# Two graph-attention layers, a residual update and a two-layer graph convolution

A Trainium2 kernel in raw Bass, and a series of changes to it. Each change is traced through the code, then its result is given.

The kernel gives each engine one hand-ordered stream inside `nc.Block()`, and named semaphores alone order the streams. TensorE forms edge counts, attention sums and weight products in the eight PSUM banks. Activation copies PSUM results to SBUF, and in the last layers it writes the high parts `yhi`, while Vector subtracts to obtain the low parts `ylo`. Sync moves weights and the output rows, and GpSimd prepares constants and adds the identity to `wux` and `wux2`. A runtime flag `is_wide` selects `messages(ct32, y32)` or `messages(ctr, yhi)` on Activation, and many SBUF buffers share bytes whose reuse is ordered by waits.

## The inputs

The reference program's inputs, by name, type and shape:

~~~text
x: float32 [1250, 768]
src: int32 [40000]
dst: int32 [40000]
L0_gnn_norm_g: float32 [768]
L0_gnn_norm_b: float32 [768]
L0_gnn_W1: float32 [768, 768]
L0_gnn_a_src1: float32 [4, 192]
L0_gnn_a_dst1: float32 [4, 192]
L0_gnn_b1: float32 [768]
L0_gnn_W2: float32 [768, 192]
L0_gnn_a_src2: float32 [2, 96]
L0_gnn_a_dst2: float32 [2, 96]
L0_gnn_b2: float32 [192]
L0_gnn_Wu: float32 [960, 768]
L0_gnn_bu: float32 [768]
L1_gnn_W1: float32 [768, 768]
L1_gnn_b1: float32 [768]
L1_gnn_W2: float32 [768, 768]
L1_gnn_b2: float32 [768]
~~~

## The kernel

This version passes the check below. Parts that the changes do not touch are left out, as marked.

~~~python
import numpy as np
from contextlib import ExitStack
import concourse.bass as bass
from concourse import mybir
F32, BF16 = mybir.dt.float32, mybir.dt.bfloat16
F16, F32R = mybir.dt.float16, mybir.dt.float32r
I32, U32, U16, I16 = mybir.dt.int32, mybir.dt.uint32, mybir.dt.uint16, mybir.dt.int16
ALU, ACT, AX = mybir.AluOpType, mybir.ActivationFunctionType, mybir.AxisListType
P = 128
N, E, D = 1250, 40000, 768
T = -(-N // P)
NP = T * P
NR = N - (T - 1) * P
KD = D // P
H1, C1 = 4, 192
H2, C2 = 2, 96
O2 = H2 * C2
HC = 96
NJ = D // HC
GW = C1 + 2
W = 32
NW = NP // W
WPT = P // W
WC = T * W
CH = -(-E // P)
UC = 2
USHIFT = UC.bit_length() - 1
PR = UC // 2
assert T * NP < 2 ** 15
UN = -(-CH // UC)
EC = 320
assert UN * UC <= EC
EG = -(-CH // P)
RING = 4
UW = 4
assert WPT * UW % RING == 0
HALF = D // 2
YA = 8
GA = 4
NYB = 3
EXACT = 4096
EPS = 1e-5
SLOPE = 0.2
NA = 6
EARLY = 2
LATE = 4
AHEAD = 5
PIECES = [(0, 512), (512, 1024), (1024, NP)]
VLO = 64
VR = VLO + H1 * T
SRC1 = 3 * H1
SRC2 = SRC1 + 6
BIG = 1e6
HUGE = 3e38
FAR = 1e30
X2 = 5
LAG = 2
A_BANKS = [(2, 3, 4), (6, 7, 4), (0, 1, 5), (2, 3, 4), (6, 7, 0), (1, 5, 2)]
B_BANKS = [(0, 1, 2), (3, 4, 5), (6, 7, 0), (1, 2, 3), (4, 5, 6), (7, 0, 1)]
H_RING = (3, 4, 6, 7)
F_RING = (2, 3, 4, 5)
assert T % 2 == 0 and PIECES[2][0] == YA * P
def build(nc, t_in, out):
    ctx = ExitStack()
    with ctx:
        base = -(-nc.sbuf_base // 64) * 64
        def at(name, shape, dt, offset):
            return nc.alloc_sbuf_tensor_at(name, shape, dt, offset=base + offset)
        R_X = 0
        R_CT = R_X + T * D * 4
        R_MASK = R_CT + T * NP * 2
        R_SPARE = R_MASK + T * NP * 2
        R_G = R_MASK + T * D * 4
        R_BIG = R_G + T * H1 * (C1 + 1) * 4
        R_WP = R_BIG + T * NP * 4
        R_T1 = R_WP + KD * H1 * GW * 4
        R_SM = R_T1 + 15616
        END = nc.sbuf_usable_end - base
# ... lines 79 to 131 left out
        wp = at("wp", [P, KD, H1, GW], F32, R_WP)
        wux2 = at("wux2", [P, KD, D], F32, R_WP)
        wuo = at("wuo", [P, H2, D], F32, R_WP)
        b2b = at("b2b", [P, O2], F32, R_T1 + 7776)
        a2b = at("a2b", [P, 2, O2], F32, R_T1 + 8544)
        ssB_a = at("ssB_a", [P, H1 - 1, NP], F32, R_WP)
        ssB_d = at("ssB_d", [P, NP], F32, R_G)
        scrap1 = at("scrap1", [P, NP], BF16, R_WP + 15360)
        scrap1b = at("scrap1b", [P, NP], BF16, R_T1 + 7680)
        scrap2b = at("scrap2b", [P, NP], BF16, R_G + 14400)
        uRow = at("uRow", [VR, P], F32R, R_T1 + 12800)
        uLine = at("uLine", [2 * T, P], F32, R_T1 + 12800)
        o2T = at("o2T", [P, 2, H2, P], F32, R_WP + 9472)
        gw1hi_b = at("gw1hi_b", [P, KD - GA, D], F32R, R_WP + 11520)
        gw2 = at("gw2", [P, KD, D], F32, R_WP)
        gw2lo = at("gw2lo", [P, KD, D], F32R, R_WP)
        ohs_abc = at("ohs_abc", [P, 3, PR, P, 2], BF16, R_T1)
        xohs = at("xohs", [P, 2, PR, P, 2], BF16, R_T1 + 3072)
        ohd_ab = at("ohd_ab", [P, 2, PR, WC, 2], BF16, R_T1 + 5120)
        xohd = at("xohd", [P, 2, PR, WC, 2], BF16, R_T1 + 10240)
        ohd_d = at("ohd_d", [P, PR, WC, 2], BF16, R_MASK + (T - 1) * NP * 2)
        vkey1 = at("vkey1", [P, WC, 2], I16, R_T1 + 7680)
        vkey2 = at("vkey2", [P, WC, 2], I16, R_T1 + 8960)
        vkey3 = at("vkey3", [P, WC, 2], I16, R_T1 + 1536)
        sRow = at("sRow", [VR, P], F32R, R_T1 + 12288)
        h2x = at("h2x", [P, T, H2, C2 + 1], F32, R_T1)
# ... lines 158 to 209 left out
        ps = ctx.enter_context(nc.psum_tensor("ps", [P, 8, 512], F32))
        def sem(name):
            return ctx.enter_context(nc.semaphore(name))
# ... lines 213 to 244 left out
        svec_hi = sem("svec_hi")
        tp_ps, tp_out = sem("tp_ps"), sem("tp_out")
        cp_ps, cp_deg = sem("cp_ps"), sem("cp_deg")
        dn_ps = sem("dn_ps")
        dn_out, x_added = sem("dn_out"), sem("x_added")
        att_pre, att_exp, att_ready, att_used = sem("att_pre"), sem("att_exp"), sem("att_ready"), sem("att_used")
        vec_ready, row_ps, row_out = sem("vec_ready"), sem("row_ps"), sem("row_out")
        bc_ps, bc_out, mx_done = sem("bc_ps"), sem("bc_out"), sem("mx_done")
        acc_ps, acc_out = sem("acc_ps"), sem("acc_out")
        terms_ready, sums_out = sem("terms_ready"), sem("sums_out")
        stage2_done = sem("stage2_done")
        o2t_ps, o2t_out, o_ps, o_out = sem("o2t_ps"), sem("o2t_out"), sem("o_ps"), sem("o_out")
        xv_ready, xsd_ready, x1_ready = sem("xv_ready"), sem("xsd_ready"), sem("x1_ready")
        zhi_out, zlo_out = sem("zhi_out"), sem("zlo_out")
        a_ps, ahi_out, alo_out = sem("a_ps"), sem("ahi_out"), sem("alo_out")
        b_ps, bhi_out, blo_out = sem("b_ps"), sem("bhi_out"), sem("blo_out")
        ones_row = sem("ones_row")
        deg_ready, sq_ready, dinv_ready = sem("deg_ready"), sem("sq_ready"), sem("dinv_ready")
        dmax_ready, dmax_ps, wide_ready = sem("dmax_ready"), sem("dmax_ps"), sem("wide_ready")
        ct32_ready = sem("ct32_ready")
        h_ps, h_pre, h_relu, h_out, hlo_out = sem("h_ps"), sem("h_pre"), sem("h_relu"), sem("h_out"), sem("hlo_out")
        gw1_hi, gw1_lo, gw2_hi, gw2_lo = sem("gw1_hi"), sem("gw1_lo"), sem("gw2_hi"), sem("gw2_lo")
        f_ps, f_out, fv_ready, fsd_ready, f_ready = sem("f_ps"), sem("f_out"), sem("fv_ready"), sem("fsd_ready"), sem("f_ready")
        stored = [sem(f"stored{k}") for k in range(NYB)]
        u_dram = nc.dram_tensor("u_dram", (H1, 2 * NP), F32).ap()
        u_written, u_in = sem("u_written"), sem("u_in")
        def chain(eng, own):
            count = [0]
            def step(ins):
                count[0] += 1
                ins.then_inc(own, 1)
                eng.wait_ge(own, count[0])
            return step
        def window_range(eng, w, *which):
            lim = {0: (0, NW * UN - 1), 1: (1, NW * UN), 2: (0, UN - UW - 1)}
            return [nc.values_load(rngrow[0:1, bass.ds(4 * w + k, 1)], engines=(eng.engine,), min_val=lim[k][0],
                                   max_val=lim[k][1], skip_runtime_bounds_check_because="clamped when the ranges are made")
                    for k in which]
        def ring_src(slot):
            return ohs_abc[:, slot, :, :, :] if slot < 3 else ohs_d[:, :, :, :]
        def ring_dst(slot):
            return ohd_ab[:, slot, :, :, :] if slot < 2 else ohd_c[:, :, :, :] if slot == 2 else ohd_d[:, :, :, :]
        def ylo(q, c0, c1):
            return ylo_a[:, q, c0:c1] if q < YA else ylo_b[:, q - YA, c0:c1]
        def gw1hi(c, c0, c1):
            return gw1hi_a[:, c, c0:c1] if c < GA else gw1hi_b[:, c - GA, c0:c1]
        def u_pieces(hp):
            return SRC1 if hp == 0 else SRC2 + 6 + 6 * (hp - H1)
        def src_row(hp):
            return ([ssB_a[:, h, :] for h in range(H1 - 1)] + [ssB_b[:, :], ssB_c[:, :], ssB_d[:, :]])[hp]
        def acc_bank(hp, b):
            return (0, 1, 2, 3, 4, 6, 7)[(5 * hp + b) % 7] if hp < H1 else b
        def att_place(n):
            return (n + NA - EARLY) % NA
        def a_place(f, k):
            c0, c1 = PIECES[k]
            first = 256 if (f, k) == (1, 2) else 0
            return ps[:, A_BANKS[f][k], first:first + c1 - c0]
        def b_place(f, k):
            c0, c1 = PIECES[k]
            return ps[:, B_BANKS[f][k], 0:c1 - c0]
        def freed(banks, n, bank):
            before = [m for m in range(n) if banks[m // 3][m % 3] == bank]
            return before[-1] + 1 if before else 0
        def lo_rows(k, f):
            c0, c1 = PIECES[k]
            a0, a1 = c0 // P, c1 // P
            return (ylo_a[:, a0:a1] if a0 < YA else ylo_b[:, a0 - YA:a1 - YA])[:, :, f * P:(f + 1) * P]
        def xt_bank(q, k):
            return (0, 7)[k] if q in (X2, X2 + 1) else 2 + k
        def xu_bank(q, k):
            return (0, 7)[k] if q == X2 else k
        def wide_counts(eng):
            eng.wait_ge(wide_ready, 1)
            return nc.values_load(wide[0:1, 0:1], engines=(eng.engine,), min_val=0, max_val=1,
                                  skip_runtime_bounds_check_because="the result of a comparison")
        block = ctx.enter_context(nc.Block())
        @block.sync
        def _(sp):
            for k in range(2):
                sp.dma_start(w1[:, :, k * HALF:(k + 1) * HALF], t_in["L0_gnn_W1"][:, k * HALF:(k + 1) * HALF].rearrange("(k p) n -> p k n", p=P)).then_inc(w1_in[k], 16)
            for k, nm in enumerate(("L0_gnn_norm_g", "L0_gnn_norm_b")):
                sp.dma_start(grows[k * KD:(k + 1) * KD, :], t_in[nm].rearrange("(k p) -> k p", p=P)).then_inc(vecs_in, 16)
            for k, nm in enumerate(("L0_gnn_a_src1", "L0_gnn_a_dst1")):
                sp.dma_start(arows[k * NJ:(k + 1) * NJ, :], t_in[nm].rearrange("h (j p) -> (h j) p", p=HC)).then_inc(vecs_in, 16)
            sp.dma_start(arows[2 * NJ:3 * NJ, :], t_in["L0_gnn_b1"].rearrange("(j p) -> j p", p=HC)).then_inc(vecs_in, 16)
            sp.wait_ge(pad_set, 1)
            full = E // P - (EG - 1) * P
            for k, a in enumerate((t_in["src"], t_in["dst"])):
                sp.dma_start(edges[:, 0:EG - 1, k, :], a[0:(EG - 1) * P * P].rearrange("(g r e) -> r g e", g=EG - 1, e=P)).then_inc(edges_in, 16)
                sp.dma_start(edges[0:full, EG - 1, k, :], a[(EG - 1) * P * P:(EG - 1) * P * P + full * P].rearrange("(r e) -> r e", e=P)).then_inc(edges_in, 16)
                sp.dma_start(edges[full:full + 1, EG - 1, k, 0:E % P], a[E - E % P:E].rearrange("(r e) -> r e", r=1)).then_inc(edges_in, 16)
            sp.dma_start(w2x[:, :, 0:C1], t_in["L0_gnn_W2"].rearrange("(j p) n -> p j n", p=HC)).then_inc(w2_in, 16)
            xin = t_in["x"]
            sp.dma_start(xs[:, 0:T - 1, :], xin[0:(T - 1) * P, :].rearrange("(t p) n -> p t n", p=P)).then_inc(x_in, 16)
            sp.wait_ge(pad_set, 2)
            sp.dma_start(xs[0:NR, T - 1, :], xin[(T - 1) * P:N, :]).then_inc(x_in, 16)
            sp.dma_start(wux[:, :, :], t_in["L0_gnn_Wu"][0:D, :].rearrange("(k p) n -> p k n", p=P)).then_inc(wux_in, 16)
            sp.wait_ge(rng_ready, 1)
            sp.dma_start(rngrow[0:1, :], rngi[:, :]).then_inc(rng_row_in, 16)
            for hp in range(1, H1):
                sp.wait_ge(row_out, 2 + hp)
                sp.dma_start(u_dram[hp, :].rearrange("(r p) -> r p", p=P), uLine[:, :]).then_inc(u_written, 16)
                sp.wait_ge(u_written, 16 * hp)
                if hp > 1:
                    sp.wait_ge(att_pre, T * (hp - 1))
                sp.dma_start(uB[:, hp % 2, :, :].rearrange("p a n -> p (a n)"), u_dram[hp:hp + 1, :].to_broadcast([P, 2 * NP])).then_inc(u_in, 16)
                if hp == 1:
                    sp.wait_ge(mx_done, H1 * T)
                    sp.dma_start(b2b[:, :], t_in["L0_gnn_b2"].rearrange("(a n) -> a n", a=1).to_broadcast([P, O2])).then_inc(l2_in, 16)
                    for k, nm in enumerate(("L0_gnn_a_src2", "L0_gnn_a_dst2")):
                        sp.dma_start(a2b[:, k, :], t_in[nm].rearrange("(a h) c -> a (h c)", a=1).to_broadcast([P, O2])).then_inc(l2_in, 16)
                    sp.dma_start(wux2[:, :, :], t_in["L0_gnn_Wu"][0:D, :].rearrange("(k p) n -> p k n", p=P)).then_inc(wux2_in, 16)
            sp.wait_ge(row_out, 2 + H1 + H2)
            sp.dma_start(u_dram[0, :].rearrange("(r p) -> r p", p=P), uLine[:, :]).then_inc(u_written, 16)
            sp.wait_ge(u_written, 16 * H1)
            sp.wait_ge(att_pre, T * H1)
            sp.dma_start(uB[:, (H1 + 1) % 2, :, :].rearrange("p a n -> p (a n)"), u_dram[0:1, :].to_broadcast([P, 2 * NP])).then_inc(u_in, 16)
            sp.wait_ge(mx_done, (H1 + H2) * T)
            sp.dma_start(gw1[:, :, :], t_in["L1_gnn_W1"].rearrange("(k p) n -> p k n", p=P)).then_inc(gw1_in, 16)
            sp.wait_ge(dn_ps, 4 * T)
            sp.dma_start(wuo[0:HC, :, :], t_in["L0_gnn_Wu"][D:D + O2, :].rearrange("(o p) n -> p o n", p=HC)).then_inc(wuo_in, 16)
            sp.dma_start(wuo[HC:HC + 1, 1, :], t_in["L0_gnn_bu"].rearrange("(a n) -> a n", a=1)).then_inc(wuo_in, 16)
            sp.wait_ge(acc_out, 5 * (H1 + H2))
            sp.dma_start(gb1b[:, :], t_in["L1_gnn_b1"].rearrange("(a n) -> a n", a=1).to_broadcast([P, D])).then_inc(gcn_in, 16)
            sp.dma_start(gb2b[:, :], t_in["L1_gnn_b2"].rearrange("(a n) -> a n", a=1).to_broadcast([P, D])).then_inc(gcn_in, 16)
            sp.wait_ge(h_ps, 2 * T)
            sp.dma_start(gw2[:, :, :], t_in["L1_gnn_W2"].rearrange("(k p) n -> p k n", p=P)).then_inc(gw2_in, 16)
            for q in range(T):
                sp.wait_ge(f_ready, q + 1)
                rows = P if q < T - 1 else NR
                sp.dma_start(out[q * P:q * P + rows, :], ybuf[0:rows, q % NYB, :]).then_inc(stored[q % NYB], 16)
            for k in range(NYB):
                sp.wait_ge(stored[k], 16 * len(range(k, T, NYB)))
        @block.gpsimd
        def _(pool):
            step = chain(pool, pool_own)
            pool.memset(edges[:, EG - 1, :, :], -1).then_inc(pad_set, 1)
            pool.wait_ge(pad_set, 1)
            pool.memset(xs[96:P, T - 1, :], 0.0).then_inc(pad_set, 1)
            pool.wait_ge(pad_set, 2)
            io = dict(allow_small_or_imprecise_dtypes=True)
            for m in (identf, identb):
                step(pool.memset(m[:, :], 0.0))
                step(pool.affine_select(out=m[:, :], in_=m[:, :], compare_op=ALU.not_equal, fill=1.0, base=0, pattern=[[-1, P]], channel_multiplier=1))
                if m is identf:
                    pool.sem_inc(ident_ready, 1)
            step(pool.memset(tri[:, :], 1.0))
            step(pool.affine_select(out=tri[:, :], in_=tri[:, :], compare_op=ALU.is_gt, fill=0.0, base=0, pattern=[[1, NW]], channel_multiplier=-1))
            step(pool.iota(chunkno[:, :], pattern=[[1, EG * P]], base=0, channel_multiplier=0, **io))
            step(pool.iota(wlim[:, :], pattern=[[W - 1, 2]], base=0, channel_multiplier=W, **io))
            step(pool.memset(ones[:, :], 1.0))
            step(pool.memset(epsc[:, :], EPS))
            step(pool.memset(farc[:, :], FAR))
            step(pool.iota(vkey[:, :, :], pattern=[[NP, T], [1, W], [0, 2]], base=0, channel_multiplier=0, **io))
            step(pool.iota(iota[:, :, :], pattern=[[1, P], [0, 2]], base=0, channel_multiplier=0, **io))
            pool.iota(wcol[:, :], pattern=[[W, NW]], base=0, channel_multiplier=0, **io).then_inc(const_a, 1)
            pool.wait_ge(const_a, 1)
            for w, table in enumerate((vkey1, vkey2, vkey3)):
                pool.iota(table[:, :, :], pattern=[[NP, T], [1, W], [0, 2]], base=W * (w + 1), channel_multiplier=0, **io).then_inc(vkeys_set, 1)
            for wu, loaded in ((wux, wux_in), (wux2, wux2_in)):
                pool.wait_ge(loaded, 16)
                for k in range(KD):
                    block_k = wu[:, k, k * P:(k + 1) * P]
                    pool.tensor_tensor(block_k, block_k, identf[:, :], ALU.add).then_inc(wu_plus, 1)
            pool.wait_ge(dn_ps, 4 * T)
            pool.memset(o2T[HC:HC + 1, :, 1, :], 1.0).then_inc(ones_row, 1)
        @block.vector
        def _(v):
            step = chain(v, v_own)
            S, Dn = edges[:, :, 0, :], edges[:, :, 1, :]
            v.wait_ge(const_a, 1)
            v.wait_ge(edges_in, 96)
            v.tensor_scalar(shi[:, :, :], S, 7, None, ALU.arith_shift_right)
            v.tensor_scalar(slo[:, :, :], S, P - 1, None, ALU.bitwise_and)
            v.tensor_reduce(dminmax[:, 0, :], Dn, AX.X, ALU.max)
            step(v.tensor_reduce(dminmax[:, 1, :], Dn.bitcast(U32), AX.X, ALU.min))
            v.scalar_tensor_tensor(shir[:, :, :], shi[:, :, :], float(NP), Dn, ALU.mult, ALU.add)
            v.tensor_copy(slor[:, :, :], slo[:, :, :])
# ... lines 424 to 462 left out
            def pair(q):
                return 2 * q + 1, min(2 * q + 3, T)
# ... lines 465 to 467 left out
            v.wait_ge(rng_row_in, 16)
            def maximum(h, q, done):
                if done > 1:
                    v.wait_ge(mx_done, done - 1)
                place = ((scrap1, scrap1b) if h < H1 else (scrap, scrap2b))[done % 2]
                v.tensor_tensor_reduce(out=place[:, 0:N], in0=src_row(h)[:, 0:N], in1=mask[:, q, 0:N], scale=1.0, scalar=-FAR,
                                       op0=ALU.subtract, op1=ALU.max, accum_out=mx[:, h % H1, q:q + 1]).then_inc(mx_done, 1)
            def one_hots(p0, src_hot, dst_hot, vk, kv, done):
                v.tensor_tensor(src_hot, iota[:, None, :, :].to_broadcast([P, PR, P, 2]), sloT[:, bass.ds(p0, PR), None, :].to_broadcast([P, PR, P, 2]), ALU.is_equal)
                v.tensor_tensor(dst_hot, vk[:, None, :, :].to_broadcast([P, PR, WC, 2]), kv[:, bass.ds(p0, PR), None, :].to_broadcast([P, PR, WC, 2]), ALU.is_equal).then_inc(done, 1)
            def window(q, r, w, limits):
                win = WPT * q + w
# ... lines 480 to 498 left out
            def tile_key(q):
                v.tensor_scalar(key[:, q % 2, :, :].rearrange("p a c -> p (a c)"), keyT[:, :, :].rearrange("p a c -> p (a c)"), wcol[:, WPT * q:WPT * q + 1], None,
                                ALU.subtract).then_inc(v_own, 1)
            def tile(q, r, behind, last, limits):
                v.wait_ge(v_own, V0 + q + 1)
# ... lines 504 to 530 left out
            def vstep(ins):
                n_own[0] += 1
                ins.then_inc(v_own, 1)
                v.wait_ge(v_own, n_own[0])
# ... lines 535 to 554 left out
            def maxima(h, q0=0, q1=T):
                v.wait_ge(bc_out, 3 * (h + 1))
                for q in range(q0, q1):
                    v.wait_ge(cp_deg, 3 * (q + 1) + 4)
                    maximum(h, q, T * h + q)
# ... lines 560 to 635 left out
            def score_terms(k):
                weights = a2b[:, k, :].rearrange("p (o n) -> p o n", o=H2)[:, None, :, :].to_broadcast([P, T, H2, C2])
                return v.tensor_tensor(terms[:, :, :, :], h2x[:, :, :, 0:C2], weights, ALU.mult)
# ... lines 639 to 641 left out
            vstep(v.tensor_copy(svec[:, 0:H2 * T], a2))
            v.tensor_tensor(svec[:, VLO:VLO + H2 * T], a2, svec[:, 0:H2 * T].bitcast(F32), ALU.subtract).then_inc(vec_ready, 1)
            v.tensor_scalar(s08[:, 0:H2, :], ssrc[:, 0:H2, :], SLOPE - 1.0, None, ALU.mult)
            score_terms(1).then_inc(terms_ready, 1)
# ... lines 646 to 655 left out
            def first_weight_low(c0, c1):
                for c in range(c0, c1):
                    v.wait_ge(gw1_hi, c + 1)
                    v.tensor_tensor(gw1lo[:, c, :], gw1[:, c, :], gw1hi(c, 0, D).bitcast(F32), ALU.subtract).then_inc(gw1_lo, 1)
            def half_stats(q, x, k):
                return v.bn_stats(stats[:, q, k, :], x[:, k * HALF:(k + 1) * HALF])
            def norm_tail(q, x, var_sem, sd_sem, dst, done):
                v.bn_aggr(mv[:, q, :], stats[:, q, :, :]).then_inc(var_sem, 1)
                v.wait_ge(sd_sem, q + 1)
                vstep(v.reciprocal(rstd[:, q:q + 1], sd[:, q:q + 1]))
                v.tensor_scalar(dst, x, mv[:, q, 0:1], rstd[:, q:q + 1], ALU.subtract, ALU.mult).then_inc(done, 1)
            v.wait_ge(att_used, (H1 + H2) * T)
            def messages(y):
                steps = n_own[0]
                def residual(q):
                    for k in range(2):
                        v.wait_ge(o_ps, 2 * q + k + 1)
                        xo = xs[:, q, k * HALF:(k + 1) * HALF]
                        v.tensor_tensor(xo, ps[:, k, 0:HALF], xo, ALU.add).then_inc(o_out, 1)
                def variance(q):
                    for k in range(2):
                        v.wait_ge(o_out, 2 * q + k + 1)
                        last = half_stats(q, xs[:, q, :], k)
                    vstep(last)
                    v.bn_aggr(mv[:, q, :], stats[:, q, :, :]).then_inc(xv_ready, 1)
                def normalised(q):
                    v.wait_ge(xsd_ready, q + 1)
                    vstep(v.reciprocal(rstd[:, q:q + 1], sd[:, q:q + 1]))
                    v.tensor_scalar(xs[:, q, :], xs[:, q, :], mv[:, q, 0:1], rstd[:, q:q + 1], ALU.subtract, ALU.mult).then_inc(x1_ready, 1)
                def message_low(q):
                    need = (3 * D * 4 // 3 * (q + 1) - 1) // (2 * NP) + 1 if q < YA else T
                    v.wait_ge(ct32_ready, need)
                    v.wait_ge(zhi_out, q + 1)
                    v.scalar_tensor_tensor(ylo(q, 0, D), xs[:, q, :], dinv[:, q:q + 1], y(q, 0, D), ALU.mult, ALU.subtract).then_inc(zlo_out, 1)
                def sums_low(f, place, hi_out, done):
                    for k in range(3):
                        v.wait_ge(hi_out, 3 * f + k + 1)
                        c0, c1 = PIECES[k]
                        v.tensor_tensor(lo_rows(k, f), place(f, k).rearrange("p (t n) -> p t n", n=P),
                                        yhi[:, c0 // P:c1 // P, f * P:(f + 1) * P].bitcast(F32), ALU.subtract).then_inc(done, 1)
                v.wait_ge(x_added, 2 * T)
                for q in range(T):
                    residual(q)
                    if q > 0:
                        normalised(q - 1)
                    variance(q)
                    if q > 0:
                        message_low(q - 1)
                normalised(T - 1)
                message_low(T - 1)
                for f in range(KD):
                    sums_low(f, a_place, ahi_out, alo_out)
                    if f == 2:
                        first_weight_low(0, KD)
# ... lines 710 to 714 left out
                def hidden_low(n):
                    q, k = n // 2, n % 2
                    v.wait_ge(h_out, n + 1)
                    v.scalar_tensor_tensor(ylo(q, k * HALF, (k + 1) * HALF), hpre[:, n % 2, :], dinv[:, q:q + 1],
                                           y(q, k * HALF, (k + 1) * HALF), ALU.mult, ALU.subtract).then_inc(hlo_out, 1)
                for n in range(2 * T):
                    q, k = n // 2, n % 2
                    v.wait_ge(h_ps, n + 1)
                    if n >= 2:
                        v.wait_ge(hlo_out, n - 1)
                    v.scalar_tensor_tensor(hpre[:, n % 2, :], ps[:, H_RING[n % 4], 0:HALF], dinv[:, q:q + 1], gb1b[:, k * HALF:(k + 1) * HALF],
                                           ALU.mult, ALU.add).then_inc(h_pre, 1)
# ... lines 727 to 729 left out
                for f in range(KD):
                    sums_low(f, b_place, bhi_out, blo_out)
                    if f == 1:
                        for c in range(KD):
                            v.wait_ge(gw2_hi, c + 1)
                            v.tensor_tensor(gw2lo[:, c, :], gw2[:, c, :], gw2hi[:, c, :].bitcast(F32), ALU.subtract).then_inc(gw2_lo, 1)
                taken, n_own[0] = n_own[0] - steps, steps
                return taken
            def wide_y(q, c0, c1):
                return y32[:, q, c0:c1]
            def narrow_y(q, c0, c1):
                return yhi[:, q, c0:c1].bitcast(F32)
# ... lines 742 to 746 left out
            for q in range(T):
                if q >= NYB:
                    v.wait_ge(stored[q % NYB], 16 * (q // NYB))
                for k in range(2):
                    v.wait_ge(f_ps, 2 * q + k + 1)
                    v.scalar_tensor_tensor(ybuf[:, q % NYB, k * HALF:(k + 1) * HALF], ps[:, F_RING[(2 * q + k) % 4], 0:HALF], dinv[:, q:q + 1],
                                           xs[:, q, k * HALF:(k + 1) * HALF], ALU.mult, ALU.add).then_inc(f_out, 1)
                    v.wait_ge(f_out, 2 * q + k + 1)
                    last = half_stats(q, ybuf[:, q % NYB, :], k)
# ... lines 756 to 758 left out
        def _(a):
            def copy(dst, src, done, **kw):
                a.activation(dst, src, ACT.Copy, **kw).then_inc(done, 1)
            for j in range(NJ):
                for k in range(2):
# ... lines 764 to 774 left out
            def deviations(q0, q1):
                a.wait_ge(var_ready, (q0 + 1) // 2 + 1)
                a.activation(sd[:, q0:q1], mv[:, q0:q1, 1:2], ACT.Sqrt, bias=epsc[:, 0:1]).then_inc(sd_ready, 1)
# ... lines 778 to 805 left out
            def x_out(i, w):
                a.wait_ge(dn_ps, 2 * T + 2 * i + w + 1)
                copy(xs[:, i, w * HALF:(w + 1) * HALF], ps[:, 2 + w, 0:HALF], x_added)
            def row_copy(k, rows):
                a.wait_ge(row_ps, k + 1)
                copy(rows[:, :], ps[0:VR, 5, 0:P], row_out)
            def source_piece(n):
                a.wait_ge(bc_ps, n + 1)
                c0, c1 = PIECES[n % 3]
                copy(src_row(n // 3)[:, c0:c1], ps[:, 4 + n % 4, 0:c1 - c0], bc_out)
            def fixed_place(q, r):
                a.activation(xh[:, r, :], xs[:, bass.ds(q, 1), :], ACT.Identity, bias=nmr[:, bass.ds(q, 1)], scale=rstd[:, bass.ds(q, 1)]).then_inc(xh_ready, 1)
            def counts_done(q, r):
                a.wait_ge(win_out, WPT * q + WPT + 2)
                copy(ct[:, :, bass.ds(q * P, P)], ctmp[:, r, :, :], ct_out)
# ... lines 821 to 854 left out
            def pieces_out(n, dsts, m0, m1):
                for m in range(m0, m1):
                    a.wait_ge(bc_ps, n + m + 1)
                    copy(dsts[m], ps[:, 6 + m % 2, 0:dsts[m].shape[1]], bc_out)
            def broadcast(k, n, rows, dsts):
                row_copy(k, rows)
                pieces_out(n, dsts, 0, len(dsts))
            def u_rows(hp):
                return [uB[:, hp % 2, j, c0:c1] for j in range(2) for c0, c1 in PIECES]
# ... lines 864 to 868 left out
            def head(hp, nxt):
                h = hp if hp < H1 else hp - H1
                for q in range(T):
# ... lines 872 to 878 left out
                            a.wait_ge(u_written, 16 * (nxt - 1))
                        copy(uLine[:, :], ps[0:2 * T, 5, 0:P], row_out)
                    if n < EARLY:
                        x_half2(X2 - 1, n)
                    if hp == H1 and q == 0:
                        x_half2(T - 2, 1)
                        a.wait_ge(row_ps, 2 + H1 + H2)
                        copy(uLine[:, :], ps[0:2 * T, 5, 0:P], row_out)
                    if hp == H1 and q in (4, 7):
                        k = (4, 7).index(q)
                        a.wait_ge(dn_ps, 2 * T + 2 * (T - 1) + k + 1)
                        copy(xs[:, T - 1, k * HALF:(k + 1) * HALF], ps[:, 6 + k, 0:HALF], x_added)
                    if hp == H1 + 1 and 1 < q < 2 + KD:
                        if q == 2:
                            a.wait_ge(gw1_in, 16)
                        copy(gw1hi(q - 2, 0, D), gw1[:, q - 2, :], gw1_hi)
            def x_transposed(q):
                if q == X2:
                    a.wait_ge(att_used, T * (H1 - 1) + T // 2)
                for k in range(2):
                    a.wait_ge(tp_ps, 2 * T + 2 * q + k + 1)
                    copy((xTd if q < X2 else xT2)[:, q % 2, 3 * k:3 * k + 3, :], ps[:, xt_bank(q, k), 0:HALF].rearrange("p (k n) -> p k n", k=3), tp_out)
            def x_half2(q, k):
                a.wait_ge(dn_ps, 2 * T + 2 * q + k + 1)
                copy(xs[:, q, k * HALF:(k + 1) * HALF], ps[:, xu_bank(q, k), 0:HALF], x_added)
            def x_out2(q):
                x_half2(q, 0)
                x_half2(q, 1)
# ... lines 907 to 941 left out
                    score_sums()
                elif q == T - 2:
                    broadcast_u(H1)
            for hp in range(H1, H1 + H2):
                head(hp, None)
            a.wait_ge(dinv_ready, 1)
            a.wait_ge(ones_row, 1)
            def messages(counts, ydst):
                def o2_transposes(q):
                    a.wait_ge(o2t_ps, q + 1)
                    if q >= 2:
                        a.wait_ge(o_ps, 2 * (q - 2) + 2)
                    copy(o2T[0:HC, q % 2, :, :], ps[0:HC, 5, 0:2 * P].rearrange("p (o n) -> p o n", o=2), o2t_out)
                def deviation(q):
                    a.wait_ge(xv_ready, q + 1)
                    a.activation(sd[:, q:q + 1], mv[:, q, 1:2], ACT.Sqrt, bias=epsc[:, 0:1]).then_inc(xsd_ready, 1)
                def count_tile(q):
                    copy(counts[:, q, :], ct[:, q, :], ct32_ready)
                def message_high(q):
                    a.wait_ge(x1_ready, q + 1)
                    copy(ydst[:, q, :], xs[:, q, :], zhi_out, scale=dinv[:, q:q + 1])
                a.wait_ge(att_used, T * (H1 + H2))
                o2_transposes(0)
                o2_transposes(1)
                count_tile(0)
                count_tile(1)
                deviation(0)
                o2_transposes(2)
                done = 2
                for q in range(T):
                    message_high(q)
                    if q + 1 < T:
                        deviation(q + 1)
                    if q + 3 < T:
                        o2_transposes(q + 3)
                    for _ in range(2 if q == 4 else 1):
                        if done < T:
                            count_tile(done)
                            done += 1
                def sums_high(f, place, sums_ps, done, last):
                    a.wait_ge(sums_ps, last)
                    for k, (c0, c1) in enumerate(PIECES):
                        if place is a_place and (f, k) == (1, 2):
                            a.wait_ge(alo_out, 3)
                        copy(yhi[:, c0 // P:c1 // P, f * P:(f + 1) * P], place(f, k).rearrange("p (t n) -> p t n", n=P), done)
                for f in range(KD):
                    sums_high(f, a_place, a_ps, ahi_out, max(3 * f + 3, 6))
                for n in range(2 * T):
                    q, k = n // 2, n % 2
                    a.wait_ge(h_pre, n + 1)
                    a.activation(hpre[:, n % 2, :], hpre[:, n % 2, :], ACT.Relu).then_inc(h_relu, 1)
                    a.wait_ge(h_relu, n + 1)
                    a.wait_ge(h_ps, 2 * q + 2)
                    copy(ydst[:, q, k * HALF:(k + 1) * HALF], hpre[:, n % 2, :], h_out, scale=dinv[:, q:q + 1])
                for f in range(KD):
                    sums_high(f, b_place, b_ps, bhi_out, 3 * f + 3)
                    if f == 1:
                        a.wait_ge(gw2_in, 16)
                        for c in range(KD):
                            copy(gw2hi[:, c, :], gw2[:, c, :], gw2_hi)
            with a.If(is_wide > 0):
                messages(ct32, y32)
            with a.Else():
                messages(ctr, yhi)
            for q in range(T):
                a.wait_ge(fv_ready, q + 1)
                a.activation(sd[:, q:q + 1], mv[:, q, 1:2], ACT.Sqrt, bias=epsc[:, 0:1]).then_inc(fsd_ready, 1)
        @block.tensor
        def _(t):
            def mm(o, lhsT, rhs, start, stop, **kw):
                return t.matmul(o, lhsT, rhs, start=start, stop=stop, **kw)
            t.sem_inc(unit_used, RING)
# ... lines 1014 to 1032 left out
            t.transpose(ps[:, 0, 0:2 * KD], grows[:, :], identf[0:2 * KD, 0:2 * KD])
            t.transpose(ps[0:HC, 1, 0:3 * NJ], arows[:, :], identf[0:3 * NJ, 0:3 * NJ]).then_inc(vec_t, 1)
            t.wait_ge(const_a, 1)
            t.wait_ge(diag_ready, 1)
# ... lines 1037 to 1043 left out
            t.wait_ge(w2_in, 16)
            def normal_transposes(q, place):
                t.wait_ge(xh_ready, q + 1)
                for k in range(2):
# ... lines 1048 to 1052 left out
            for k in range(KD):
                if k == 2:
                    t.wait_ge(keys_out, 1)
                    t.wait_ge(cnt_ready, 1)
                    mm(ps[0:NW, 4, 0:1], tri[:, :], rng[:, 3:4], True, True).then_inc(base_ps, 1)
                for hh in range(2):
                    n = 2 * k + hh
# ... lines 1060 to 1075 left out
            def edge_window(q, w, limits):
# ... lines 1077 to 1089 left out
                with t.Fori(first, end) as n:
# ... lines 1091 to 1094 left out
                    last.then_inc(extra_used, 1)
                mm(ps[:, w % 2, bass.ds(q * W, W)], identb[:, :], identb[:, w * W:(w + 1) * W], False, True, skip_group_check=True).then_inc(win_ps, 1)
                return nxt
            def count_transposes(q, r):
# ... lines 1099 to 1159 left out
            def x_wu(q):
                for k in range(2):
                    x_wu_half(q, k, xu_bank(q, k))
            def to_row(k, vec):
                t.wait_ge(vec_ready, k + 1)
                t.wait_ge(row_out, k)
                t.transpose(ps[0:VR, 5, 0:P], vec[:, :].bitcast(F32), identf[:, :]).then_inc(row_ps, 1)
            def broadcast(k, n, vec, rows, parts):
                to_row(k, vec)
                row_pieces(k, n, rows, 0, 3 * parts)
            def row_pieces(k, n, rows, m0, m1):
                t.wait_ge(row_out, k + 1)
                for m in range(m0, m1):
# ... lines 1173 to 1178 left out
            def broadcast_u(hp):
                broadcast(1 + hp + (hp >= H1), u_pieces(hp), uvecs, uRow, 2)
# ... lines 1181 to 1252 left out
            for hp in range(H1, H1 + H2):
                if hp == H1 + 1:
                    is_wide = wide_counts(t)
                head(hp, None)
            def split_product(bank, stat, mov, c, done):
                mm(bank, stat[0], mov[0], c == 0, False)
                mm(bank, stat[0], mov[1], False, False)
                last = mm(bank, stat[1], mov[0], False, c == KD - 1)
                if c == KD - 1:
                    last.then_inc(done, 1)
            def o2_transposes(q):
                t.wait_ge(acc_out, 5 * (H1 + H2 - 1) + q // 2 + 1)
                if q > 0:
                    t.wait_ge(o2t_out, q)
                for o in range(H2):
                    last = t.transpose(ps[0:HC, 5, o * P:(o + 1) * P], out2[:, q, o * C2:(o + 1) * C2], identf[:, :])
                last.then_inc(o2t_ps, 1)
            def o_half(q, k):
                t.wait_ge(o2t_out, q + 1)
                if q > 0:
                    t.wait_ge(o_out, 2 * (q - 1) + k + 1)
                else:
                    t.wait_ge(acc_out, 5 * (H1 + H2 - 1) + k + 1)
                mm(ps[:, k, 0:HALF], o2T[0:HC, q % 2, 0, :], wuo[0:HC, 0, k * HALF:(k + 1) * HALF], True, False)
                mm(ps[:, k, 0:HALF], o2T[0:HC + 1, q % 2, 1, :], wuo[0:HC + 1, 1, k * HALF:(k + 1) * HALF], False, True).then_inc(o_ps, 1)
            def first_layer(counts, parts):
                def sums(f, q):
                    for n, part in enumerate(parts):
                        t.wait_ge((zhi_out, zlo_out)[n], q + 1)
                        final = q == T - 1 and n == len(parts) - 1
                        for k, (c0, c1) in enumerate(PIECES):
                            if q == 0 and n == 0:
                                t.wait_ge(alo_out, freed(A_BANKS, 3 * f + k, A_BANKS[f][k]) if f >= 2 else 0)
                            last = mm(a_place(f, k), part(q, f * P, (f + 1) * P), counts[:, q, c0:c1], q == 0 and n == 0 and (f, k) != (1, 2), final,
                                      skip_group_check=True)
                            if final:
                                last.then_inc(a_ps, 1)
                def pair(q):
                    t.wait_ge(ct32_ready, q + 1)
                    sums(0, q)
                    sums(1, q)
                t.wait_ge(row_out, 2 + H1 + H2)
                t.wait_ge(wuo_in, 32)
                o2_transposes(0)
                o_half(0, 0)
                o2_transposes(1)
                o_half(0, 1)
                for q in range(1, T):
                    o_half(q, 0)
                    if q + 1 < T:
                        o2_transposes(q + 1)
                    o_half(q, 1)
                    if q == LAG:
                        t.wait_ge(acc_out, 5 * (H1 + H2))
                    if q >= LAG:
                        pair(q - LAG)
                t.wait_ge(o_out, 2 * T)
                for q in range(T - LAG):
                    sums(2, q)
                for q in range(T - LAG, T):
                    pair(q)
                    sums(2, q)
                for f in range(3, KD):
                    for q in range(T):
                        sums(f, q)
                t.wait_ge(gw1_lo, KD)
                for n in range(2 * T):
                    q, k = n // 2, n % 2
                    if n < 4:
                        t.wait_ge(alo_out, freed(A_BANKS, 3 * KD, H_RING[n]))
                    else:
                        t.wait_ge(h_pre, n - 3)
                    for c in range(KD):
                        if n == 0 or c == KD - 1:
                            t.wait_ge(alo_out, 3 * c + 1 + next(m for m, (_, c1) in enumerate(PIECES) if q * P < c1))
                        split_product(ps[:, H_RING[n % 4], 0:HALF], (yhi[:, q, c * P:(c + 1) * P], ylo(q, c * P, (c + 1) * P)),
                                      (gw1hi(c, k * HALF, (k + 1) * HALF), gw1lo[:, c, k * HALF:(k + 1) * HALF]), c, h_ps)
            def second_layer(counts, parts):
                for f in range(KD):
                    for q in range(T):
                        if f == 0:
                            t.wait_ge(hlo_out, 2 * q + 2)
                        for n, part in enumerate(parts):
                            final = q == T - 1 and n == len(parts) - 1
# ... lines 1337 to 1354 left out
            def gcn(counts, parts):
                first_layer(counts, parts)
                second_layer(counts, parts)
# ... lines 1358 to 1362 left out
_INS = ["x", "src", "dst", "L0_gnn_norm_g", "L0_gnn_norm_b", "L0_gnn_W1", "L0_gnn_a_src1", "L0_gnn_a_dst1", "L0_gnn_b1",
        "L0_gnn_W2", "L0_gnn_a_src2", "L0_gnn_a_dst2", "L0_gnn_b2", "L0_gnn_Wu", "L0_gnn_bu", "L1_gnn_W1", "L1_gnn_b1",
        "L1_gnn_W2", "L1_gnn_b2"]
def kernel(**inputs):
# ... lines 1367 to 1372 left out
    for name in _INS:
        a = _np.ascontiguousarray(inputs[name])
        arrays[f"in_{name}"] = a
        tensors[name] = nc.dram_tensor(f"in_{name}", a.shape, _mybir.dt.from_np(a.dtype), kind="ExternalInput").ap()
    out = nc.dram_tensor("out", (N, D), _mybir.dt.float32, kind="ExternalOutput").ap()
# ... lines 1378 to 1380 left out
~~~

## The check

Each version is built for the chip and then run in the instruction-level simulator with its race detector on. The run must end, and the outputs must be finite and agree with the reference within bounds. A version can fail by a data race (a PSUM bank conflict among them), a semaphore race, a deadlock, NaN or inf, wrong values, a read of memory that it has not written, or a refusal by the build. The simulator fills memory that was never written with NaN and refuses most reads of bytes that still belong to an earlier tile.

## Change 1, to the kernel above

~~~diff
--- before.py
+++ after.py
@@ -984,6 +984,7 @@
                         if place is a_place and (f, k) == (1, 2):
                             a.wait_ge(alo_out, 3)
                         copy(yhi[:, c0 // P:c1 // P, f * P:(f + 1) * P], place(f, k).rearrange("p (t n) -> p t n", n=P), done)
+                a.wait_ge(zlo_out, T)
                 for f in range(KD):
                     sums_high(f, a_place, a_ps, ahi_out, max(3 * f + 3, 6))
                 for n in range(2 * T):
@@ -993,6 +994,7 @@
                     a.wait_ge(h_relu, n + 1)
                     a.wait_ge(h_ps, 2 * q + 2)
                     copy(ydst[:, q, k * HALF:(k + 1) * HALF], hpre[:, n % 2, :], h_out, scale=dinv[:, q:q + 1])
+                a.wait_ge(hlo_out, 2 * T)
                 for f in range(KD):
                     sums_high(f, b_place, b_ps, bhi_out, 3 * f + 3)
                     if f == 1:
~~~

The change adds two Activation waits, on `zlo_out` reaching `T` before the first-layer `sums_high` loop and on `hlo_out` reaching `2 * T` before the second-layer one. Two things are to be checked: whether `message_low` can bring `zlo_out` to `T` without any Activation instruction behind the first wait, and whether `hidden_low` can bring `hlo_out` to `2 * T` without any behind the second.

`message_low(q)` increments `zlo_out` once in each of its ten calls. It waits for at most 10 on `ct32_ready` and for `q + 1` on `zhi_out`. Ahead of the new wait, Activation issues ten `count_tile` copies (2 first, 4 for `q` 0 to 3, 2 at `q == 4`, 2 for `q` 5 and 6), ten `message_high` and every `deviation` and `o2_transposes`. Between the `o_half` calls, `pair(q - LAG)` needs at most `q - 1` on `zlo_out`, which `message_low(q - 2)` gives in Vector's trip `q - 1`, before `residual(q)`. For `f` 0 and 1 the `alo_out` wait is for 0. So `zlo_out` reaches 10 while Activation stands there.

`hidden_low(n)` waits only for `h_out` at `n + 1`, and all twenty `h_out` copies stand ahead of the second wait. TensorE's `h_ps` products need at most 18 on `alo_out`, fed by the eighteen first-layer `ahi_out` copies, also ahead. `second_layer` itself waits for `hlo_out` at `2 * q + 2`, 20 at `q` = 9, before the sums Activation awaits next. Added waits remove no order.

Verdict: it passes the check.

Result: the version passed the check.

## Change 2, on top of change 1

~~~diff
--- before.py
+++ after.py
@@ -994,7 +994,6 @@
                     a.wait_ge(h_relu, n + 1)
                     a.wait_ge(h_ps, 2 * q + 2)
                     copy(ydst[:, q, k * HALF:(k + 1) * HALF], hpre[:, n % 2, :], h_out, scale=dinv[:, q:q + 1])
-                a.wait_ge(hlo_out, 2 * T)
                 for f in range(KD):
                     sums_high(f, b_place, b_ps, bhi_out, 3 * f + 3)
                     if f == 1:
~~~

The change removes the Activation wait on `hlo_out` that stood before the second-layer `sums_high` loop. Two things are to be checked: whether the `hlo_out` waits in `second_layer`, carried through `b_ps`, order every `hidden_low` read of `y` before `sums_high` overwrites `yhi` in both branches, and whether the `gw2hi` copies at `f == 1` touch no bytes that the Vector engine may still be reading.

`second_layer` has `t.wait_ge(hlo_out, 2 * q + 2)` under `if f == 0:`, outside the loop over `parts`. Both branches therefore pass it for `q` 0 to 9, ending at 20. `hidden_low` adds one per call, so 20 means all twenty reads of `y` have finished. The sums announced by `b_ps` end at `final = q == T - 1 and n == len(parts) - 1`, behind that wait. The Trainium skill's page "PSUM — Partial Sum Buffer" says matmuls start and complete in program order. `sums_high(0, ...)` waits for `b_ps` at 3 before its first copy to `yhi`, so every such read precedes it.

The `gw2hi` copies stand behind `sums_high(1, ...)`, which waits for `b_ps` at 6. That already implies `hlo_out` at 20, exactly the count the removed line asked for. Vector's queue is strict FIFO, so the same instructions, through the last `hidden_low`, have finished before each copy, whatever bytes `gw2hi` has. Vector's own reads of `gw2hi` wait for `gw2_hi` at `c + 1`. No order is lost.

Verdict: it passes the check.

Result: the version passed the check.

## Change 3, to the kernel above

~~~diff
--- before.py
+++ after.py
@@ -981,9 +981,7 @@
                 def sums_high(f, place, sums_ps, done, last):
                     a.wait_ge(sums_ps, last)
                     for k, (c0, c1) in enumerate(PIECES):
-                        if place is a_place and (f, k) == (1, 2):
-                            a.wait_ge(alo_out, 3)
-                        copy(yhi[:, c0 // P:c1 // P, f * P:(f + 1) * P], place(f, k).rearrange("p (t n) -> p t n", n=P), done)
+                        copy(ydst[:, c0 // P:c1 // P, f * P:(f + 1) * P], place(f, k).rearrange("p (t n) -> p t n", n=P), done)
                 for f in range(KD):
                     sums_high(f, a_place, a_ps, ahi_out, max(3 * f + 3, 6))
                 for n in range(2 * T):
~~~

The change makes `sums_high` write `ydst` instead of `yhi` and drops its wait on `alo_out` before the copy of piece (1, 2). Two things are to be checked: whether `ydst` in the `messages(ct32, y32)` branch gives `sums_low` and `split_product` the rounded sums they read through `yhi`, and whether that copy stays ordered against `sums_low` reading piece (0, 2) in PSUM bank 4.

`messages` is called with `y32` and with `yhi`. In the second call `ydst` is `yhi`, so nothing moves. In the first the copy writes `y32`, which `wide_y` returns without the bitcast `narrow_y` needs, so it is plain F32. `sums_low` still subtracts `yhi`, and `split_product` still reads it. With shared bytes the low part is the sum minus itself; with separate bytes `yhi` lacks the sums. That branch is faulty.

`A_BANKS[0]` is `(2, 3, 4)` and `A_BANKS[1]` is `(6, 7, 4)`: pieces (0, 2) and (1, 2) are columns 0–255 and 256–511 of bank 4. `max(3 * f + 3, 6)` is 6 for both `f`, so Activation's six copies run with no wait on Vector. The third brings `ahi_out` to 3 and releases Vector's read of piece (0, 2); the sixth reads the same bank, and neither waits for the other. The Trainium skill's page "PSUM — Partial Sum Buffer" says such reads collide even on disjoint columns. This comes in the first layer of either branch, before outputs exist.

Verdict: it fails with a data race.

Result: the version failed with a data race.

~~~text
PsumBankConflict: PSUM bank conflict (core 0): DVE READ(ps) and the earlier Activation READ(ps) both use PSUM bank 4, partitions 0-31, and nothing orders them: the earlier instruction is Activation instruction #496 and engine DVE is only synchronized with Activation instructions through #493. Two engines may not access one 2048-byte PSUM bank within the same 32-partition quadrant at the same time, reads included and whether or not their bytes overlap (here partitions 0-127 on Activation and 0-127 on DVE): the bank is one single-ported RAM per partition and the hardware does not arbitrate. On trn2 the NEFF runs to completion and NRT reports TRAINIUM_NC_ERROR_TYPE_PSUM_COLLISION (NRT_EXEC_COMPLETED_WITH_ERR, code 1004), a colliding read can return corrupted data and a colliding Activation or DVE write is mostly dropped; measured for every pairing of a PE write, an Activation read or write and a DVE read or write in one block, clean across quadrants and across banks. Order the two with a semaphore wait, or put them on different banks. (neuron-cc's scheduler fences such pairs, in a pass concourse does not run; Tile serializes the accesses to each PSUM bank.)
[cut]
~~~
